# A change to a kernel

A Trainium2 kernel in raw Bass. Each change is traced through the code before it is run; then its result is given, and at the end why.

## The inputs

From the reference program:

~~~python
kernel_name = 'mk_adaln_d2_jaxref_r4_bd1af2'
~~~

The reference program's inputs, by name, type and shape:

~~~text
L0_attn_x: float32 [1, 4096, 256]
L0_attn_norm1_w: float32 [256]
L0_attn_Wq: float32 [256, 256]
L0_attn_Wk: float32 [256, 256]
L0_attn_Wv: float32 [256, 256]
L0_attn_beta_w: float32 [256, 1]
L0_attn_beta_b: float32 [1]
L0_attn_Wo: float32 [256, 256]
L0_attn_alpha_logit: float32 [256]
L0_attn_norm2_w: float32 [256]
L0_attn_w_gate: float32 [256, 512]
L0_attn_w_up: float32 [256, 512]
L0_attn_w_down: float32 [512, 256]
L0_ffn_router_W: float32 [2, 256, 6]
L0_ffn_router_b: float32 [2, 6]
L0_ffn_gate_bias: float32 [2, 6]
L0_ffn_exp_Wup: float32 [6, 256, 256]
L0_ffn_exp_bup: float32 [6, 256]
L0_ffn_exp_Wg: float32 [6, 256, 256]
L0_ffn_exp_bg: float32 [6, 256]
L0_ffn_exp_Wdown: float32 [6, 256, 256]
L0_ffn_exp_bdown: float32 [6, 256]
L0_ffn_share_Wup: float32 [256, 512]
L0_ffn_share_bup: float32 [512]
L0_ffn_share_Wg: float32 [256, 256]
L0_ffn_share_bg: float32 [256]
L0_ffn_share_Wdown: float32 [256, 256]
L0_ffn_share_bdown: float32 [256]
L0_ffn_norm_w: float32 [2, 256]
L0_c: float32 [1, 256]
L0_wmod: float32 [256, 1536]
L1_attn_beta: float32 [16]
L1_attn_Wq: float32 [256, 256]
L1_attn_bq: float32 [256]
L1_attn_Wk: float32 [256, 256]
L1_attn_bk: float32 [256]
L1_attn_Wv: float32 [256, 256]
L1_attn_bv: float32 [256]
L1_attn_Wo: float32 [256, 256]
L1_attn_bo: float32 [256]
L1_ffn_norm_weight: float32 [256]
L1_ffn_gate_w: float32 [8, 256]
L1_ffn_w1: float32 [8, 512, 256]
L1_ffn_b1: float32 [8, 512]
L1_ffn_w2: float32 [8, 256, 512]
L1_ffn_b2: float32 [8, 256]
L1_c: float32 [1, 256]
L1_wmod: float32 [256, 1536]
~~~

## The kernel

This version passes the check below. Parts that the changes do not touch are left out, as marked.

~~~python
import concourse.bass as bass
from concourse import mybir
from contextlib import ExitStack
F32, F32R, I32, BF16 = mybir.dt.float32, mybir.dt.float32r, mybir.dt.int32, mybir.dt.bfloat16
ALU, ACT = mybir.AluOpType, mybir.ActivationFunctionType
AX = mybir.AxisListType
P = 128
N, D = 4096, 256
KD = D // P
NT = N // P
TB = 512
NB = N // TB
# ... lines 13 to 23 left out
QB = BS // P
PICKS = 2
SLOT_TOP = PICKS * N
CLOSE_BUFS = 4
AHEAD = 6
LN_EPS, RMS_EPS = 1e-5, 1e-6
BIG = 3.0e38
COL = {}
_n = 0
for _name, _w in (("norm1", KD), ("norm2", KD), ("alpha", KD), ("norm3", KD), ("bq", KD), ("bk", KD), ("bv", KD),
                  ("hbeta", KD), ("c0", KD), ("c1", KD), ("bup", U0 * KD), ("bg", U0 * KD), ("b1", E1 * KH)):
    COL[_name] = _n
    _n += _w
NCOL = _n
ROW = {}
_n = 0
for _name, _w in (("norm_w", R0 * D), ("rb", R0 * E0), ("gb", R0 * E0), ("beta_b", 1)):
    ROW[_name] = _n
    _n += _w
NROW = _n
def blocks_of(experts):
    return PICKS * N // BS + experts - 1
NBB, NBD = blocks_of(E0), blocks_of(E1)
# ... lines 47 to 53 stand in the diff
for _name, _w in (("iota", P), ("iotaq", NQD), ("turn", COLS), ("before", P), ("p1", 1), ("thr", N // BS), ("blk", NBD), ("slot", NQD), ("reset", EP * NT), ("norm3", D)):
    DISP[_name] = slice(_n, _n + _w)
    _n += _w
NDISP = _n
def uses_of(count, ways, i):
    return (count - i + ways - 1) // ways
class Names(dict):
    def __getattr__(self, name):
        return self[name]
    def __setattr__(self, name, value):
        self[name] = value
class Signal:
    def __init__(self, sem, per=1, credit=0):
        self.sem, self.per, self.credit = sem, per, credit
    def at(self, t, k=None):
        return t * self.per + (self.credit + (self.per if k is None else k))
    def again(self, turns, per=None):
        return Signal(self.sem, self.per if per is None else per, self.credit + turns * self.per)
class Chain:
    def __init__(self, sem):
        self.sem, self.base, self.n = sem, 0, 0
    def loop(self, t, per):
        self.before, self.base, self.n, self.per = self.base + self.n, self.base + self.n + t * per, 0, per
# ... lines 77 to 79 left out
    def next(self):
        self.n += 1
        return self.base + self.n
def rsqrt(g, link, out, x, neg_half, scale, eps, floor=None):
# ... lines 84 to 106 left out
def mid(vec, n):
    return vec.unsqueeze(1).broadcast_to([P, n, vec.shape[1]])
def spread(cols, w):
    return cols.unsqueeze(2).broadcast_to([P, cols.shape[1], w])
# ... lines 111 to 446 left out
def a_vector(v, b, s, link):
# ... lines 448 to 502 left out
    def block(t, more, behind, last):
# ... lines 504 to 506 left out
        v.tensor_tensor(four(b.a[:, :]), four(B[4][:, :]), spread(b.beta[:, :], P), ALU.mult).then_inc(s.a.sem, 1)
        v.wait_ge(s.pt_ps.sem, s.pt_ps.at(t))
        v.tensor_tensor(four(b.pT[:, :]), four(B[5][:, :]), mid(b.upper, CT), ALU.mult).then_inc(s.pT.sem, 1)
        v.wait_ge(s.a.sem, s.a.at(t))
        v.tensor_tensor(four(b.tT[:, :]), four(b.a[:, :]), mid(b.mask0, CT), ALU.mult).then_inc(link.sem, 1)
        v.wait_ge(link.sem, link.next())
        v.tensor_tensor(four(b.xx[:, :]), mid(b.ident, CT), four(b.tT[:, :]), ALU.subtract).then_inc(s.x.sem, 1)
        v.wait_ge(s.aTm0.sem, s.aTm0.at(t))
        v.tensor_tensor(four(b.xT[:, :]), mid(b.ident, CT), four(b.aTm[0][:, :]), ALU.subtract).then_inc(s.xT.sem, 1)
# ... lines 516 to 531 left out
        v.tensor_tensor(four(b.tT[:, :]), four(b.xT[:, :]), spread(b.beta[:, :], P), ALU.mult).then_inc(s.tT.sem, 1)
# ... lines 533 to 536 left out
        for c in range(CT):
            v.wait_ge(s.dm_ps.sem, s.dm_ps.at(t, c + 1))
            v.wait_ge(s.m.sem, s.m.at(t, c))
            old, new = b.m[c % 2], b.m[1 - c % 2]
            v.tensor_tensor(new.rearrange("p k n -> p (k n)"), old.rearrange("p k n -> p (k n)"), B[7][:, :], ALU.add).then_inc(s.m.sem, 1)
# ... lines 542 to 593 left out
def a_gpsimd(g, b, s, link):
# ... lines 595 to 615 left out
    def block(t, more, behind, last):
# ... lines 617 to 619 left out
        for l in range(LEVELS):
# ... lines 621 to 624 left out
            g.tensor_tensor(four(b.aTm[l % 2][:, :]), four(b.aT[:, :]), mid(b.maskT[:, l, :], CT), ALU.mult).then_inc((s.aTm if l else s.aTm0).sem, 1)
# ... lines 626 to 644 left out
def routing_vector(v, b, s, link, kind):
    E = E1 if kind == "D" else E0
# ... lines 647 to 649 left out
    rank = mid(b.rank[:, 0:E], NT)
    if kind == "D":
        v.tensor_copy(z, g).then_inc(link.sem, 1)
        v.wait_ge(link.sem, link.next())
    else:
        row = ROW["gb"] + (kind == "B1") * E0
        v.tensor_tensor(z, g, mid(b.rows[:, row:row + E0], NT), ALU.add).then_inc(link.sem, 1)
        v.wait_ge(link.sem, link.next())
    for pick, gate in ((one, ga), (two, gb)):
# ... lines 659 to 667 left out
        v.tensor_tensor(t, z, spread(top, E), ALU.is_equal).then_inc(link.sem, 1)
# ... lines 669 to 673 left out
        v.tensor_tensor(pick, t, spread(top, E), ALU.is_equal).then_inc(link.sem, 1)
# ... lines 675 to 683 left out
    v.tensor_tensor(gb, gb, top, ALU.subtract).then_inc(s.gates[kind].sem, 1)
    v.wait_ge(s.gate_exp[kind].sem, s.gate_exp[kind].at(0))
# ... lines 686 to 693 left out
def routing_scalar(act, b, s, kind):
    act.wait_ge(s.gates[kind].sem, s.gates[kind].at(0))
    act.activation(b.r_ga[:, :], b.r_ga[:, :], ACT.Exp).then_inc(s.gate_exp[kind].sem, 1)
    act.activation(b.r_gb[:, :], b.r_gb[:, :], ACT.Exp).then_inc(s.gate_exp[kind].sem, 1)
class Step:
    def __init__(self, i, kind, n, load, fresh, before):
        self.i, self.kind, self.n, self.load, self.fresh, self.before = i, kind, n, load, fresh, before
        self.rnd = i // STEPS
        self.out = None if kind == "new" else i - (self.rnd + 1) * NB
        self.first_out = self.rnd * OUTS
        self.dense = kind != "sort"
        self.par, self.unit, self.k = i % 2, {"new": 0, "old": 1}.get(kind), n % NBB
class Round:
    def __init__(self, rnd):
        self.rnd, self.first, self.count = rnd, rnd * STEPS, STEPS
        order = [("new", t) for t in range(NB)] + [("old", t) for t in range(NB)] + [("sort", k) for k in range(NBB)]
        self.steps, users = [], {}
        for j, (kind, n) in enumerate(order):
            load = {"new": 0, "old": 1}.get(kind, 2 + n)
            i = self.first + j
            self.steps.append(Step(i, kind, rnd * (NBB if kind == "sort" else NB) + n, rnd * LB + load, load not in users, users.get(load - 2)))
            users[load] = self.steps[-1]
    def at(self, j):
        return self.steps[j] if 0 <= j < self.count else None
def turn_steps(rnd):
    turn = Round(rnd)
    for j in range(-1, turn.count):
        yield j, turn.at(j), turn.at(j + 1), turn.at(j + 2)
# ... lines 722 to 798 left out
def product_of(b, st):
    return b.shared[:, st.n % NB, :, :] if st.kind == "new" else b.gs
# ... lines 801 to 842 left out
def b_tensor(pe, b, s, r, rnd):
    B = b.bank
    part = lambda st, mat, k, c0, w: tuple(x[st.load % 2][:, mat * KD + k, c0:c0 + w] for x in (b.w_hi, b.w_lo))
    def turn(st):
        if st.kind == "new":
            pe.wait_ge(r.h.sem, r.h.at(st.n))
            src = lambda c, f: tile_of(b, st.n, c)[:, f * P:(f + 1) * P]
        elif st.kind == "old":
# ... lines 851 to 856 left out
        if st.i > rnd * STEPS:
            pe.wait_ge(r.gT_lo.sem, r.gT_lo.at(st.i - 1))
            if st.kind == "new":
# ... lines 860 to 881 left out
    def up(st):
        if st.fresh:
            pe.wait_ge(r.wu_lo.sem, r.wu_lo.at(st.load))
        if st.kind == "new":
# ... lines 886 to 910 left out
    def inverse(j):
        pe.wait_ge(r.hot_in.sem, r.hot_in.at(4 * rnd + j))
        pe.wait_ge(r.hot_turn.sem, r.hot_turn.at(4 * rnd + j))
        pe.wait_ge(r.hot_part.sem, r.hot_part.at(4 * rnd + j))
        for col in range(COLS // 4):
            ins = pe.matmul(B[6][:, 0:2 * NQB], b.hot_in[:, col, :], b.hot_id[:, col, :, :].rearrange("p a q -> p (a q)"), start=col == 0, stop=col == COLS // 4 - 1)
        ins.then_inc(r.inverse.sem, 1)
    for j, now, after, third in turn_steps(rnd):
        if now is None:
            turn(after)
            logits(after)
        if after is not None:
            gate(after)
        if third is not None:
            if j == COUNT_AT + 1:
                pe.wait_ge(r.ranked.sem, r.ranked.at(rnd))
            if INVERT_AT < j <= INVERT_AT + 4:
                pe.wait_ge(r.inverted.sem, r.inverted.at(4 * rnd + j - INVERT_AT - 1))
            turn(third)
        if after is not None:
            up(after)
        if now is not None and now.out is not None:
            down(now)
        if third is not None and third.kind == "new":
            logits(third)
        if j == COUNT_AT:
            pe.wait_ge(r.gT_lo.sem, r.gT_lo.at(third.i))
            counts()
        if INVERT_AT <= j < INVERT_AT + 4:
            pe.wait_ge(r.gT_lo.sem, r.gT_lo.at(third.i))
            inverse(j - INVERT_AT)
def b_scalar(act, b, s, r, rnd):
# ... lines 943 to 960 left out
    def taken(st):
        for f in range(KD):
# ... lines 963 to 966 left out
            if st.kind == "new":
# ... lines 968 to 970 left out
    def gated(st):
        for o in range(KD):
# ... lines 973 to 975 left out
            if st.out is None:
                if rnd == 1 and o == 0:
                    act.wait_ge(r.joined.sem, r.joined.at(st.n - NB))
# ... lines 979 to 981 left out
    def rounded_product(st):
        for o in range(KD):
            if st.kind == "old":
                act.wait_ge(r.joined.sem, r.joined.at(st.n, o + 1))
# ... lines 986 to 988 left out
            act.activation(b.m_hi[st.par][:, o, :], b.gs[:, o, :], ACT.Copy).then_inc(r.m_hi.sem, 1)
    def hot_part(j):
        act.wait_ge(r.hot_at.sem, r.hot_at.at(4 * rnd + j))
        act.activation(b.hot_id[:, :, 1, :], b.hot_at[:, :, :], ACT.Copy, scale=b.disp[:, DISP["p1"]]).then_inc(r.hot_part.sem, 1)
# ... lines 993 to 998 left out
    for j, now, after, third in turn_steps(rnd):
        if now is None:
            gate_weights(after)
            taken(after)
            up_weights(after)
        if third is not None and third.fresh:
            gate_weights(third)
        if after is not None:
            gated(after)
        if third is not None:
            taken(third)
            if third.fresh:
                up_weights(third)
        if after is not None:
            if after.out is not None:
                rounded_product(after)
            if after.fresh:
                down_weights(after)
# ... lines 1017 to 1020 left out
        if j == ROUTE_AT:
            routing_scalar(act, b, s, ("B0", "B1")[rnd])
        if INVERT_AT <= j < INVERT_AT + 4:
            hot_part(j - INVERT_AT)
# ... lines 1025 to 1055 left out
def b_vector(v, b, s, link, r, rnd):
# ... lines 1057 to 1094 left out
    def logits(st):
        v.wait_ge(r.logit_ps.sem, r.logit_ps.at(st.n))
        t, row = st.n % NB, ROW["rb"] + rnd * E0
        v.tensor_tensor(b.logits[:, t * CT:(t + 1) * CT, 0:E0], B[0][:, 0:CT * E0].rearrange("p (c e) -> p c e", c=CT),
                        mid(b.rows[:, row:row + E0], CT), ALU.add).then_inc(r.logits.sem, 1)
    def low(hi, lo, st, a, z):
        v.wait_ge(hi.sem, hi.at(st.load))
        v.tensor_tensor(b.w_lo_flat[st.load % 2][:, a:z], b.w_raw[st.load % 2][:, a:z], f32(b.w_hi_flat[st.load % 2][:, a:z]), ALU.subtract).then_inc(lo.sem, 1)
    def up_weights(st):
        low(r.wu_hi, r.wu_lo, st, 0, WM)
    def gate_weights(st):
        low(r.wg_hi, r.wg_lo, st, WM, 2 * WM)
    def down_weights(st):
        low(r.wd_hi, r.wd_lo, st, 2 * WM, 3 * WM)
    def taken(st):
        for f in range(KD):
            v.wait_ge(r.gT_hi.sem, r.gT_hi.at(st.i, f + 1))
            if st.kind == "new":
                v.wait_ge(r.hT.sem, r.hT.at(st.n, f + 1))
            v.tensor_tensor(b.gT_lo[st.par][:, f, :], B[6 + f][:, :], f32(b.gT_hi[st.par][:, f, :]), ALU.subtract).then_inc(r.gT_lo.sem, 1)
    def gated(st):
        for o in range(KD):
            v.wait_ge(r.sg.sem, r.sg.at(st.i, o + 1))
            v.wait_ge(r.up_ps.sem, r.up_ps.at(st.i, o + 1))
            gs = product_of(b, st)[:, o, :]
# ... lines 1120 to 1129 stand in the diff
    def send(st):
        if st.kind == "sort" and st.n >= 2:
            v.wait_ge(r.scattered[st.n % 2].sem, r.scattered[st.n % 2].at(st.n // 2 - 1))
        if st.kind == "old":
            v.wait_ge(r.row_kept[st.n % 2].sem, r.row_kept[st.n % 2].at(st.n // 2))
        for i in range(2):
            v.wait_ge(r.down_ps.sem, r.down_ps.at(st.out, i + 1))
            if st.dense:
                y = tile_of(b, st.n)[:, 2 * i * D:2 * (i + 1) * D]
                v.tensor_tensor(y, y, B[4 + i][:, :], ALU.add).then_inc(r.o.sem, 1)
            else:
                v.tensor_tensor(b.sent[st.n % 2][:, 2 * i:2 * i + 2, :], B[4 + i][:, :].rearrange("p (c n) -> p c n", c=2), mid(b.w_b2[st.n % 3], 2), ALU.add).then_inc(r.o.sem, 1)
    if rnd == 0:
        far(0)
        near(0)
        far(1)
        near(1)
        far(2)
    else:
        far(0)
        far(1)
# ... lines 1151 to 1153 left out
    for j, now, after, third in turn_steps(rnd):
        if now is None:
            gate_weights(after)
            taken(after)
            up_weights(after)
            logits(after)
        elif after is not None and after.kind == "new":
            logits(after)
        if third is not None:
            if third.fresh:
                gate_weights(third)
            taken(third)
            if third.fresh:
                up_weights(third)
        if after is not None:
            gated(after)
            if after.fresh:
                down_weights(after)
        if now is not None and now.out is not None:
            send(now)
        far(j + 4)
        near(j + 3)
        if j == ROUTE_AT:
            routing_vector(v, b, s, link, ("B0", "B1")[rnd])
            picked_vector(v, b, link, r, rnd)
        if j == COUNT_AT:
# ... lines 1180 to 1182 left out
        if INVERT_AT <= j < INVERT_AT + 4:
            inverted_vector(v, b, link, r, rnd, j - INVERT_AT)
            if j < INVERT_AT + 3:
                hot_vector(v, b, r, rnd, j - INVERT_AT + 1)
        if j == INVERT_AT + 3:
# ... lines 1188 to 1191 left out
def ranks_vector(v, b, link, r, rnd):
    E, nblk = E0, NBB
    table = lambda name: b.disp[:, DISP[name]]
# ... lines 1195 to 1197 left out
    v.tensor_tensor_scan(b.upto, table("reset")[:, 0:E * NT], tile, 0.0, ALU.mult, ALU.add).then_inc(link.sem, 1)
    v.wait_ge(link.sem, link.next())
    v.tensor_tensor(b.rank_of, b.upto, tile, ALU.subtract).then_inc(link.sem, 1)
    v.tensor_tensor(b.over, by_expert(b.upto)[:, :, NT - 1:NT].broadcast_to([P, E, N // BS]), mid(table("thr"), E), ALU.is_gt).then_inc(link.sem, 1)
# ... lines 1202 to 1209 left out
    v.tensor_tensor(b.past, spread(table("blk")[:, 0:nblk], E), mid(b.last_block, nblk), ALU.is_ge).then_inc(link.sem, 1)
    v.wait_ge(link.sem, link.next())
    v.wait_ge(r.ranked.sem, r.ranked.at(rnd))
    v.scalar_tensor_tensor(by_expert(b.rank_of), spread(b.first_block, NT), float(BS), by_expert(b.rank_of), ALU.mult, ALU.add).then_inc(link.sem, 1)
# ... lines 1214 to 1217 left out
    v.tensor_scalar(b.expert_i, b.expert_f, float(E - 1), float(NS), ALU.min, ALU.add).then_inc(r.expert.sem, 1)
def places_vector(v, b, link, r):
    E = E0
    one, two = b.r_one[:, :, 0:E0], b.r_two[:, :, 0:E0]
    by_expert = lambda ap: ap.rearrange("p (e t) -> p e t", e=E)
    for i, pick in enumerate((one, two)):
        v.tensor_tensor(b.where, pick.rearrange("p t e -> p e t"), by_expert(b.rank_of), ALU.mult).then_inc(link.sem, 1)
        v.wait_ge(link.sem, link.next())
        v.tensor_reduce(b.slot_f[:, i * NT:(i + 1) * NT], b.where.rearrange("p e t -> p t e"), AX.X, ALU.add).then_inc(link.sem, 1)
        v.wait_ge(link.sem, link.next())
    v.tensor_copy(b.slot_i, b.slot_f).then_inc(link.sem, 1)
    v.wait_ge(link.sem, link.next())
    v.tensor_scalar(b.in_i, b.slot_i, P - 1, None, ALU.bitwise_and).then_inc(link.sem, 1)
    v.tensor_scalar(b.at_i, b.slot_i, 7, None, ALU.logical_shift_right).then_inc(link.sem, 1)
    v.wait_ge(link.sem, link.next())
    v.tensor_copy(b.in_f, b.in_i).then_inc(link.sem, 1)
    v.wait_ge(link.sem, link.next())
    v.tensor_copy(b.at_f, b.at_i).then_inc(link.sem, 1)
    v.wait_ge(link.sem, link.next())
    v.wait_ge(link.sem, link.next())
def hot_vector(v, b, r, rnd, j):
# ... lines 1239 to 1246 stand in the diff
    if j == 0:
        v.tensor_copy(b.found, got).then_inc(r.inverted.sem, 1)
    else:
        v.wait_ge(r.inverted.sem, r.inverted.at(4 * rnd + j - 1))
        v.tensor_tensor(b.found, b.found, got, ALU.add).then_inc(r.inverted.sem, 1)
    v.wait_ge(r.inverted.sem, r.inverted.at(4 * rnd + j))
def index_vector(v, b, link, r):
    v.scalar_tensor_tensor(b.source, b.found[:, 0:NQB], float(P), b.found[:, NQB:2 * NQB], ALU.mult, ALU.add).then_inc(link.sem, 1)
    v.wait_ge(link.sem, link.next())
    v.tensor_scalar(b.gather_i, b.source, float(N - 1), None, ALU.add).then_inc(link.sem, 1)
    v.scalar_tensor_tensor(b.padding, b.source, 0.0, b.disp[:, DISP["slot"]][:, 0:NQB], ALU.is_equal, ALU.mult).then_inc(link.sem, 1)
    v.wait_ge(link.sem, link.next())
    v.tensor_scalar(b.gather_i, b.gather_i, N - 1, None, ALU.bitwise_and).then_inc(r.gather_at.sem, 1)
    v.wait_ge(link.sem, link.next())
    v.scalar_tensor_tensor(b.scatter_i, b.source, -1.0, b.padding, ALU.add, ALU.add).then_inc(r.scatter_at.sem, 1)
def b_gpsimd(g, b, s, r, dram, rnd):
    def rs(t):
        par = t % 2
        g.wait_ge(r.mv.sem, r.mv.at(t))
        absorb(g, b, par)
        g.tensor_scalar(b.p_rs[par][:, :], b.p_mv[par][:, :, 1:2].squeeze(2), 1.0, LN_EPS, ALU.mult, ALU.add).then_inc(r.var.sem, 1)
        g.wait_ge(r.var.sem, r.var.at(t))
        g.tensor_tensor(b.p_rs[par][:, :], b.p_rs[par][:, :], b.neg_half[:, 0:CT], ALU.pow).then_inc(r.rs.sem, 1)
    def hot(j):
# ... lines 1271 to 1276 stand in the diff
            g.wait_ge(r.gT_ps.sem, r.gT_ps.at(first_sort(kg - 4)))
        else:
            g.wait_ge(r.gT_ps.sem, r.gT_ps.at(rnd * STEPS + 2 * NB - 1))
        for c in range(QB):
            q = k * QB + c
            g.indirect_dma_start(b.got[:, kg % 4, c, :], None, dram.rows[rnd], bass.IndirectOffsetOnAxis(b.gather_i[:, q:q + 1], 0)).then_inc(r.gathered[kg % 4].sem, 16)
    def scatters(k):
        kg = rnd * NBB + k
        g.wait_ge(r.o.sem, r.o.at(sort_out(kg)))
        for c in range(QB):
            q = k * QB + c
            g.indirect_dma_start(dram.kept[rnd], bass.IndirectOffsetOnAxis(b.scatter_i[:, q:q + 1], 0), b.sent[kg % 2][:, c, :], None).then_inc(r.scattered[kg % 2].sem, 16)
    for t in range(NB):
        if rnd == 0:
# ... lines 1291 to 1300 stand in the diff
        if k + AHEAD < NBB:
            gathers(k + AHEAD)
        scatters(k)
def bias_table_vector(v, b, link, raw, tmp):
    v.tensor_copy(tmp.bitcast(F32R), raw).then_inc(link.sem, 1)
    v.wait_ge(link.sem, link.next())
    v.tensor_scalar(raw, raw, b.ident[:, 1:2], None, ALU.mult).then_inc(link.sem, 1)
    v.wait_ge(link.sem, link.next())
    v.tensor_scalar(b.row_sign[:, :], b.ident[:, 1:2], -2.0, 1.0, ALU.mult, ALU.add).then_inc(link.sem, 1)
    v.wait_ge(link.sem, link.next())
    v.scalar_tensor_tensor(b.bias_all[:, :], tmp, b.row_sign[:, :], raw, ALU.mult, ALU.add).then_inc(link.sem, 1)
    v.wait_ge(link.sem, link.next())
def softplus_scale_vector(v, b, s, link):
    v.wait_ge(s.head_scale.sem, s.head_scale.at(0))
    v.tensor_scalar(b.c_scale[:, :], b.c_scale[:, :], DH ** -0.5, None, ALU.mult).then_inc(link.sem, 1)
    v.wait_ge(link.sem, link.next())
    for j, name in enumerate(("bq", "bk")):
        v.tensor_tensor(b.c_bias[:, j * KD:(j + 1) * KD], b.cols[:, COL[name]:COL[name] + KD], b.c_scale[:, :], ALU.mult).then_inc(link.sem, 1)
        v.wait_ge(link.sem, link.next())
def close_sync(sp, b, s, r, d, dram):
    for par in range(2):
        sp.wait_ge(r.scattered[par].sem, r.scattered[par].at((2 * NBB - 1 - par) // 2))
# ... lines 1323 to 1427 left out
def m_vector(v, b, s, link, r, p, m):
# ... lines 1429 to 1470 left out
    def divide(t):
# ... lines 1472 to 1478 left out
        for i in range(2):
            n = b.c_num[:, 2 * i:2 * i + 2, :]
            v.tensor_tensor(heads(n), heads(B[6 + i][:, :].rearrange("p (c n) -> p c n", c=2)), spread(b.c_den[:, 2 * i * HEADS:(2 * i + 2) * HEADS], DH), ALU.mult).then_inc(m.num.sem, 1)
        v.wait_ge(m.rden.sem, m.rden.at(t))
        for i in range(2):
            n = b.c_num[:, 2 * i:2 * i + 2, :]
            v.wait_ge(m.num.sem, m.num.at(t, i + 1))
            v.tensor_tensor(heads(n), heads(n), spread(b.c_rden[:, 2 * i * HEADS:(2 * i + 2) * HEADS], DH), ALU.mult).then_inc(m.out.sem, 1)
    def project(t):
        if t >= 1:
            v.wait_ge(m.x.sem, m.x.at(t - 1))
        for i in range(2):
            v.wait_ge(m.o_ps.sem, m.o_ps.at(t, i + 1))
            v.tensor_tensor(b.c_o[:, 2 * i:2 * i + 2, :], B[5 - i][:, :].rearrange("p (c n) -> p c n", c=2), mid(b.c_bo, 2), ALU.add).then_inc(m.o_taken.sem, 1)
# ... lines 1493 to 1593 left out
def d_prep_vector(v, b, s, r):
# ... lines 1595 to 1614 left out
    def normalise(t):
# ... lines 1616 to 1620 left out
        for c in range(CT):
            v.scalar_tensor_tensor(b.p_xn[par][:, c, :], b.p_h[par][:, c, :], b.p_rs2[par][:, c:c + 1], b.disp[:, DISP["norm3"]],
# ... lines 1623 to 1703 left out
def dispatch_vector(v, b, s, link, r, E, nblk):
    nq = nblk * QB
    one, two = b.r_one[:, :, 0:E], b.r_two[:, :, 0:E]
    table = lambda name: b.disp[:, DISP[name]]
# ... lines 1708 to 1711 left out
    v.tensor_tensor_scan(b.upto, table("reset")[:, 0:E * NT], tile, 0.0, ALU.mult, ALU.add).then_inc(link.sem, 1)
    v.wait_ge(link.sem, link.next())
    v.tensor_tensor(b.rank_of, b.upto, tile, ALU.subtract).then_inc(link.sem, 1)
    v.tensor_tensor(b.over, by_expert(b.upto)[:, :, NT - 1:NT].broadcast_to([P, E, N // BS]), mid(table("thr"), E), ALU.is_gt).then_inc(link.sem, 1)
# ... lines 1716 to 1724 left out
    v.tensor_tensor(b.past, spread(table("blk")[:, 0:nblk], E), mid(b.last_block, nblk), ALU.is_ge).then_inc(link.sem, 1)
    v.wait_ge(link.sem, link.next())
    v.scalar_tensor_tensor(by_expert(b.rank_of), spread(b.first_block, NT), float(BS), by_expert(b.rank_of), ALU.mult, ALU.add).then_inc(link.sem, 1)
    v.wait_ge(link.sem, link.next())
    v.tensor_reduce(b.expert_f, b.past, AX.X, ALU.add).then_inc(link.sem, 1)
    v.wait_ge(link.sem, link.next())
    v.wait_ge(link.sem, link.next())
    v.tensor_scalar(b.expert_i, b.expert_f, float(E - 1), None, ALU.min).then_inc(r.expert.sem, 1)
    for i, pick in enumerate((one, two)):
        v.tensor_tensor(b.where, pick.rearrange("p t e -> p e t"), by_expert(b.rank_of), ALU.mult).then_inc(link.sem, 1)
        v.wait_ge(link.sem, link.next())
        v.tensor_reduce(b.slot_f[:, i * NT:(i + 1) * NT], b.where.rearrange("p e t -> p t e"), AX.X, ALU.add).then_inc(link.sem, 1)
        v.wait_ge(link.sem, link.next())
    v.tensor_copy(b.slot_i, b.slot_f).then_inc(link.sem, 1)
    v.wait_ge(link.sem, link.next())
    v.tensor_scalar(b.in_i, b.slot_i, P - 1, None, ALU.bitwise_and).then_inc(link.sem, 1)
    v.tensor_scalar(b.at_i, b.slot_i, 7, None, ALU.logical_shift_right).then_inc(link.sem, 1)
    v.wait_ge(link.sem, link.next())
    v.tensor_copy(b.in_f, b.in_i).then_inc(link.sem, 1)
    v.wait_ge(link.sem, link.next())
    v.tensor_copy(b.at_f, b.at_i).then_inc(link.sem, 1)
    v.wait_ge(link.sem, link.next())
    v.wait_ge(link.sem, link.next())
    for par in range(2):
        v.wait_ge(r.row_kept[par].sem, r.row_kept[par].at(NB // 2 - 1))
# ... lines 1750 to 1757 stand in the diff
    v.scalar_tensor_tensor(b.source, b.found[:, 0:nq], float(P), b.found[:, nq:2 * nq], ALU.mult, ALU.add).then_inc(link.sem, 1)
    v.wait_ge(link.sem, link.next())
    v.tensor_scalar(b.gather_i, b.source, float(N - 1), None, ALU.add).then_inc(link.sem, 1)
    v.scalar_tensor_tensor(b.padding, b.source, 0.0, table("slot")[:, 0:nq], ALU.is_equal, ALU.mult).then_inc(link.sem, 1)
    v.wait_ge(link.sem, link.next())
    v.tensor_scalar(b.gather_i, b.gather_i, N - 1, None, ALU.bitwise_and).then_inc(r.gather_at.sem, 1)
    v.wait_ge(link.sem, link.next())
    v.scalar_tensor_tensor(b.scatter_i, b.source, -1.0, b.padding, ALU.add, ALU.add).then_inc(r.scatter_at.sem, 1)
def dispatch_tensor(pe, b, r, E, nblk):
    nq = nblk * QB
    pe.wait_ge(r.picked.sem, r.picked.at(0))
    flat_picked = b.picked.rearrange("p e t -> p (e t)")
    pe.matmul(b.bank[0][:, 0:E * NT], b.before, flat_picked, start=True, stop=True)
    pe.matmul(b.bank[1][:, 0:E * NT], b.every, flat_picked, start=True, stop=True).then_inc(r.counted.sem, 1)
    for j in range(4):
        pe.wait_ge(r.hot_in.sem, r.hot_in.at(j))
        pe.wait_ge(r.hot_turn.sem, r.hot_turn.at(j))
        pe.wait_ge(r.hot_part.sem, r.hot_part.at(j))
        for col in range(j * COLS // 4, (j + 1) * COLS // 4):
            ins = pe.matmul(b.bank[2][:, 0:2 * nq], b.hot_in[:, col, :], b.hot_id[:, col, :, :].rearrange("p a q -> p (a q)"), start=col == 0, stop=col == COLS - 1)
    ins.then_inc(r.inverse.sem, 1)
def dispatch_scalar(act, b, r):
    for j in range(4):
        cs = slice(j * COLS // 4, (j + 1) * COLS // 4)
        act.wait_ge(r.hot_at.sem, r.hot_at.at(j))
        act.activation(b.hot_id[:, cs, 1, :], b.hot_at[:, cs, :], ACT.Copy, scale=b.disp[:, DISP["p1"]]).then_inc(r.hot_part.sem, 1)
def dispatch_gpsimd(g, b, r, nblk):
    for j in range(4):
        cs = slice(j * COLS // 4, (j + 1) * COLS // 4)
        g.wait_ge(r.hot_at.sem, r.hot_at.at(j))
        g.tensor_tensor(b.hot_id[:, cs, 0, :], b.hot_at[:, cs, :], spread(b.disp[:, DISP["turn"]][:, cs], nblk * QB), ALU.mult).then_inc(r.hot_turn.sem, 1)
# ... lines 1789 to 1814 left out
def d_gpsimd(g, b, r, rows, kept):
    def gathers(k):
        par = k % 4
        if k >= 4:
            g.wait_ge(r.gT_ps.sem, r.gT_ps.at(k - 4))
        for c in range(QB):
            g.indirect_dma_start(b.got[par][:, c, :], None, rows, bass.IndirectOffsetOnAxis(b.gather_i[:, k * QB + c:k * QB + c + 1], 0)).then_inc(r.gathered[par].sem, 16)
# ... lines 1822 to 1827 left out
    g.wait_ge(r.gather_at.sem, r.gather_at.at(0))
    for k in range(AHEAD):
        gathers(k)
    g.wait_ge(r.scatter_at.sem, r.scatter_at.at(0))
    for k in range(NBD):
        if k + AHEAD < NBD:
            gathers(k + AHEAD)
# ... lines 1835 to 1921 left out
def d_vector(v, b, r):
# ... lines 1923 to 1938 left out
    def send(k):
        if k >= 2:
            v.wait_ge(r.scattered[k % 2].sem, r.scattered[k % 2].at(k // 2 - 1))
        for i in range(2):
            v.wait_ge(r.down_ps.sem, r.down_ps.at(k, i + 1))
            v.tensor_tensor(b.sent[k % 2][:, 2 * i:2 * i + 2, :], B[4 + i][:, :].rearrange("p (c n) -> p c n", c=2), mid(b.w_b2[k % 4], 2), ALU.add).then_inc(r.o.sem, 1)
# ... lines 1945 to 1980 left out
def program(nc, d, out):
    ctx = ExitStack()
    with ctx:
        b = Names()
        b.gpsimd, b.scalar = nc.gpsimd, nc.scalar
        def sb(scope, name, shape, dt=F32):
            return scope.enter_context(nc.sbuf_tensor(name, shape, dt))[(slice(None),) * len(shape)]
        def signal(name, per=1, credit=0):
            return Signal(ctx.enter_context(nc.semaphore(name)), per, credit)
        def signals(prefix, table):
            return {name: signal(prefix + name, *(spec if isinstance(spec, tuple) else (spec,))) for name, spec in table.items()}
# ... lines 1992 to 2034 left out
                b.sg = sb(late, "a_sg", [P, KH, TB])
                b.mm_hi = sb(late, "a_mm_hi", [P, KH, TB], F32R)
                b.mm_lo = sb(late, "a_mm_lo", [P, KH, TB], F32R)
        s_table = signals("", dict(load_small=80, load_x0=16, load_x=16, a_scaled=1, a_hi_done=1, set=1, alpha_e=1, h1_kept=1, stored=16, a_w=len(A_MATS), stats=CT, mv=CT, rs1=1, xn=CT, h1=CT, ss1=CT,
                               rs2=1, hn=CT, hT_ps=KD, hT_hi=KD, hT_lo=KD, k_ps=CT, kss=CT, rk=1, k=CT, beta_e=CT, v_ps=KD, q_ps=KD, av=KD,
                               ema=KD, qT=KD, vtok_ps=2, vtok=2, kT_ps=KD, kT=KD, g_ps=1, pt_ps=1, a=1, pT=1, aT_ps=1, aT=1, aTm0=1, aTm=LEVELS - 1,
                               x=LEVELS - 1, xT=LEVELS, ax_ps=LEVELS - 1, ax=LEVELS - 1, xax_ps=LEVELS - 2, xaxT_ps=LEVELS - 1, tT=1, wT_ps=KD, wT=KD,
                               u_ps=CT, u=CT, dm_ps=CT, m=(CT, 1), oT_ps=1, oT_hi=KD, oT_lo=KD, wo_ps=2, xa=2, ss2=CT, rs3=1, hn2=CT,
                               h2T_ps=KD, h2T_hi=KD, h2T_lo=KD, gate_ps=KH, up_ps=KH, sg=KH, mm=KH, mm_hi=KH, mm_lo=KH, down_ps=2, y=(2, 1),
                               gy=CT, x_done=CT))
        s = Names(**s_table)
        s.load_a = [signal("load_" + name, 16) for name, _, _, _ in A_MATS]
        s.silu_c = [signal(f"silu_c{i}") for i in range(2)]
        s.silu_rep = [signal(f"silu_rep{i}", KD) for i in range(2)]
        s.load_wmod = [signal(f"load_wmod{i}", 16) for i in range(2)]
        s.mod_ps = [signal(f"mod_ps{i}", 3) for i in range(2)]
        s.mod_raw = [signal(f"mod_raw{i}", 3) for i in range(2)]
        s.mod = [signal(f"mod{i}") for i in range(2)]
        after_a = ctx.enter_context(ExitStack())
        b.rank = sb(after_a, "rank", [P, EP])
        b.row_sign = sb(after_a, "row_sign", [P, 1])
        b.ones_r = sb(after_a, "ones_r", [P, P], F32R)
# ... lines 2057 to 2062 stand in the diff
        b.p_rs, b.p_rs2, b.p_ss = ([sb(after_a, f"p_{n}{i}", [P, CT]) for i in range(2)] for n in ("rs", "rs2", "ss"))
        def dispatch_buffers(scope, name, E, nblk):
            n = name + "_"
            nq = nblk * QB
            b.gather_i, b.scatter_i, b.expert_i = (sb(scope, n + what, [P, w], I32) for what, w in (("gather_i", nq), ("scatter_i", nq), ("expert_i", nblk)))
            b.picked = sb(scope, n + "picked", [P, E, NT], BF16)
            b.upto, b.rank_of = sb(scope, n + "upto", [P, E * NT]), sb(scope, n + "rank_of", [P, E * NT])
            b.over = sb(scope, n + "over", [P, E, N // BS])
# ... lines 2071 to 2077 stand in the diff
            b.hot_in, b.hot_at = sb(scope, name + "_hot_in", [P, cols, P], BF16), sb(scope, name + "_hot_at", [P, cols, nq], BF16)
            b.hot_id = sb(scope, name + "_hot_id", [P, cols, 2, nq], BF16)
        with ExitStack() as sc:
            b.bias_all = sb(sc, "bias_all", [P, D], F32R)
            b.w_raw = [sb(sc, f"w_raw{i}", [P, 3 * WM]) for i in range(2)]
            b.w_hi_flat, b.w_lo_flat = ([sb(sc, f"w_{n}{i}", [P, 3 * WM], F32R) for i in range(2)] for n in ("hi", "lo"))
            b.w_hi, b.w_lo = ([w[:, :].rearrange("p (m n) -> p m n", n=D) for w in ws] for ws in (b.w_hi_flat, b.w_lo_flat))
            b.w_cols, b.w_b2 = ([sb(sc, f"w_{n}{i}", [P, w]) for i in range(3)] for n, w in (("cols", 2 * KD), ("b2", D)))
            b.got = sb(sc, "got", [P, 4, QB, D])
            b.back = [b.got[:, 2 * i:2 * i + 2, :, :] for i in range(2)]
            b.gT_hi, b.gT_lo = ([sb(sc, f"{n}{i}", [P, KD, BS], F32R) for i in range(2)] for n in ("gT_hi", "gT_lo"))
            b.p_hT = sb(sc, "p_hT", [P, KD, TB])
            b.bias_cols = sb(sc, "bias_cols", [P, U0, 2 * KD])
            b.gs = sb(sc, "gs", [P, KD, BS])
            b.up_turned = b.got.rearrange("p a c n -> p (a c n)").rearrange("p (e n) -> p e n", e=U0)
            dispatch_buffers(sc, "b", E0, NBB)
            with ExitStack() as fold:
                b.gate_raw = sb(fold, "gate_raw", [P, U0 - NS + 1, WM])
            b.m_hi, b.m_lo = ([sb(sc, f"{n}{i}", [P, KD, BS], F32R) for i in range(2)] for n in ("m_hi", "m_lo"))
            with ExitStack() as over:
                b.sent = [sb(over, f"sent{i}", [P, QB, D]) for i in range(2)]
                b.junk = sb(over, "junk", [P, 2, D])
            hot_buffers(sc, "b", NQB, COLS // 4)
            b.shared = sb(sc, "shared", [P, NB, KD, TB])
# ... lines 2102 to 2116 left out
        with ExitStack() as sc:
# ... lines 2118 to 2128 left out
            with ExitStack() as e:
                hot_buffers(e, "d", NQD, COLS)
# ... lines 2131 to 2136 left out
        b_table = dict(stats=(CT, NB), mv=(CT, NB), var=(1, 3 * NB), rs=(1, 3 * NB), xn=(CT, 2 * NB), h=(CT, 2 * NB), gT_ps=(KD, 2 * STEPS), gT_hi=(KD, 2 * STEPS),
                       gT_lo=(KD, 2 * STEPS), hT=(KD, 2 * NB), logit_ps=(1, 2 * NB), logits=(1, 2 * NB), wu_hi=(1, 2 * LB), wu_lo=(1, 2 * LB), wg_hi=(1, 2 * LB),
                       wg_lo=(1, 2 * LB), wd_hi=(1, 2 * LB), wd_lo=(1, 2 * LB), up_ps=(KD, 2 * STEPS), folded=(1, U0), bias_folded=(1, 1), gate_ps=(KD, 2 * STEPS),
                       sg=(KD, 2 * STEPS), m=(KD, 2 * STEPS), m_hi=(KD, 2 * OUTS), m_lo=(KD, 2 * OUTS), down_ps=(2, 2 * OUTS), o=(2, 2 * OUTS), joined=(KD, 2 * NB),
                       picked=(1, 2), counted=(1, 2), ranked=(1, 2), expert=(1, 2), hot_at=(1, 8), hot_in=(1, 8), hot_turn=(1, 8), hot_part=(1, 8),
                       inverse=(1, 8), inverted=(1, 8), gather_at=(1, 2), scatter_at=(1, 2), weighed=(CT, 2 * NB), mixed=(CT, 2 * NB), added=(1, 2 * NB), ss=(CT, 2 * NB),
# ... lines 2143 to 2159 left out
        rc = Names(**{name: s_table[old].again(NB, per) for name, (old, per) in dict(
# ... lines 2161 to 2173 left out
        internal = lambda name, n: nc.dram_tensor(name, (n, D), F32, kind="Internal").ap()
        dram = Names(x=internal("b_x", N), folded=nc.dram_tensor("b_folded", (U0, P, WM), F32, kind="Internal").ap(), bias_cols=nc.dram_tensor("b_bias_cols", (U0, P, 2 * KD), F32, kind="Internal").ap(),
                     rows=[internal(f"b_rows{i}", N) for i in range(R0)], kept=[internal(f"b_kept{i}", SLOT_TOP + NBB * BS) for i in range(R0)])
        def sync_b(sp):
# ... lines 2178 to 2185 left out
            for i, kind in enumerate(("B0", "B1")):
                sp.dma_start(b.router[kind][:, :, :], d["router"][i].rearrange("(k p) e -> p k e", p=P)).then_inc(s.load_b.sem, 16)
            sp.dma_start(b.router["D"][:, :, :], d["gate_w"].rearrange("(k p) e -> p k e", p=P)).then_inc(s.load_b.sem, 16)
            sp.dma_start(b.disp, d["disp"]).then_inc(s.load_b.sem, 16)
            sp.wait_ge(s.zeroed.sem, s.zeroed.at(0))
            for row in range(2):
                sp.dma_start(bB.junk[row:row + 1, 0, :], d["b_share"]).then_inc(s.load_b.sem, 16)
            for rnd in range(R0):
                b_sync(sp, bB, s, rb, d, dram, rnd)
            close_sync(sp, bC, s, rb, d, dram)
        def gpsimd_b(g, link):
            g.wait_ge(s.x_done.sem, s.x_done.at(last))
            g.memset(bB.junk[:, 0, :], 0.0).then_inc(s.zeroed.sem, 1)
            for rnd in range(R0):
                b_gpsimd(g, bB, s, rb, dram, rnd)
        def scalar_b(act):
            fold_scalar(act, bB, rb)
            act.wait_ge(s.x_done.sem, s.x_done.at(last))
            for rnd in range(R0):
                b_scalar(act, bB, s, rb, rnd)
        def vector_b(v, link):
            v.wait_ge(s.x_done.sem, s.x_done.at(last))
            v.wait_ge(s.load_b.sem, s.load_b.at(0))
            v.tensor_copy(b.ones_r[:, :], b.ones[:, :]).then_inc(link.sem, 1)
            v.wait_ge(link.sem, link.next())
# ... lines 2211 to 2216 stand in the diff
            bias_table_vector(v, bB, link, bB.junk[:, 0, :], bB.junk[:, 1, :])
            fold_vector(v, bB, rb)
            for rnd in range(R0):
                b_vector(v, bB, s, link, rb, rnd)
        def tensor_b(pe):
            fold_tensor(pe, bB, rb)
            pe.wait_ge(s.x_done.sem, s.x_done.at(last))
            for rnd in range(R0):
                b_tensor(pe, bB, s, rb, rnd)
        def gpsimd_c(g, link):
            m_gpsimd(g, bC, rb, rp, rc)
        def scalar_c(act):
            m_scalar(act, bC, s, rb, rp, rc)
        def vector_c(v, link):
            m_vector(v, bC, s, link, rb, rp, rc)
        def tensor_c(pe):
            m_tensor(pe, bC, s, rb, rp, rc)
        d_table = dict(stats=("stats", CT), mv=("mv", CT), var=("var", 1), rs=("rs", 1), xn=("xn", CT), h=("h", CT), ss=("ss", CT), var2=("wu_hi", 1),
                       rs2=("wu_lo", 1), hn=("weighed", CT), gh=("mixed", CT), xh=("added", CT), hT_ps=("hT", KD), hT=("folded", KD), logit_ps=("logit_ps", 1), logits=("logits", 1),
                       picked=("picked", 1), counted=("counted", 1), expert=("expert", 1), hot_at=("hot_at", 1), hot_in=("hot_in", 1), hot_turn=("hot_turn", 1),
                       hot_part=("hot_part", 1), inverse=("inverse", 1), gather_at=("gather_at", 1), scatter_at=("scatter_at", 1), gT_ps=("gT_ps", KD), gT_hi=("gT_hi", KD),
                       gT_lo=("gT_lo", KD), w1_hi=("wg_hi", 1), w1_lo=("wg_lo", 1), w2_hi=("wd_hi", 1), w2_lo=("wd_lo", 1), up_ps=("up_ps", KH), m=("m", KH), m_hi=("m_hi", KH),
                       m_lo=("m_lo", KH), down_ps=("down_ps", 2), o=("o", 2), weighed=("bias_folded", CT), mixed=("gate_ps", CT), gated=("sg", CT), summed=("x", CT))
        rd = Names(**{name: after_b(old, per) for name, (old, per) in d_table.items()})
# ... lines 2241 to 2359 left out
def dispatch_tables(norm):
# ... lines 2361 to 2363 left out
    parts = {"iota": rows(p), "iotaq": rows(np.arange(NQD)), "turn": rows(np.arange(COLS)), "before": (p[:, None] < p[None, :]).astype(np.float32),
             "p1": (p + 1.0)[:, None], "thr": rows(np.arange(N // BS) * BS), "blk": rows(np.arange(NBD)),
             "slot": SLOT_TOP + 1.0 + P * np.arange(NQD)[None, :] + p[:, None], "reset": rows(np.tile(np.arange(NT) > 0, EP)), "norm3": rows(norm)}
    return np.concatenate([parts[n] for n in DISP], axis=1).astype(np.float32)
def laid_out(i):
# ... lines 2369 to 2401 left out
    w["disp"] = dispatch_tables(i["L1_ffn_norm_weight"])
    w["w_gate"], w["w_up"], w["w_down"] = g("w_gate"), g("w_up"), g("w_down")
    return {k: np.ascontiguousarray(v) for k, v in w.items()}
def kernel(**inputs):
# ... lines 2406 to 2410 left out
    d = {k[3:]: nc.dram_tensor(k, v.shape, mybir.dt.from_np(v.dtype), kind="ExternalInput").ap() for k, v in arrays.items()}
    out = nc.dram_tensor("out_x", (N, D), F32, kind="ExternalOutput").ap()
# ... lines 2413 to 2415 left out
~~~

## The check

Each version is built for the chip and then run in the instruction-level simulator with its race detector on. The run must end, and the outputs must be finite and agree with the reference within bounds. A version can fail by a data race, a semaphore race, a deadlock, NaN or inf, wrong values, a read of memory that it has not written, or a refusal by the build. The simulator fills memory that was never written with NaN and refuses most reads of bytes that still belong to an earlier tile.

## Change 1, to the kernel above

~~~diff
--- before.py
+++ after.py
@@ -47,7 +47,7 @@
 NQB, NQD = NBB * QB, NBD * QB
 STEPS, LB, WM = 2 * NB + NBB, 2 + NBB, KD * D
 OUTS = STEPS - NB
-ROUTE_AT, COUNT_AT, INVERT_AT = NB - 1, NB, NB + 1
+ROUTE_AT, COUNT_AT, INVERT_AT = NB - 2, NB - 1, NB
 COLS = PICKS * NT
 DISP = {}
 _n = 0
@@ -1120,10 +1120,6 @@
             v.scalar_tensor_tensor(gs, B[o][:, :], b_bias(b, st, 0, o), gs, ALU.add, ALU.mult).then_inc(r.m.sem, 1)
         if st.out is None:
             return
-        if st.kind == "old":
-            for o in range(KD):
-                v.wait_ge(r.m.sem, r.m.at(st.i, o + 1))
-                v.tensor_tensor(b.gs[:, o, :], b.gs[:, o, :], b.shared[:, st.n % NB, o, :], ALU.add).then_inc(r.joined.sem, 1)
         for o in range(KD):
             v.wait_ge(r.m_hi.sem, r.m_hi.at(st.out, o + 1))
             v.tensor_tensor(b.m_lo[st.par][:, o, :], b.gs[:, o, :], f32(b.m_hi[st.par][:, o, :]), ALU.subtract).then_inc(r.m_lo.sem, 1)
@@ -1239,8 +1235,8 @@
     cs = slice(j * COLS // 4, (j + 1) * COLS // 4)
     if j:
         v.wait_ge(r.inverse.sem, r.inverse.at(4 * rnd + j - 1))
-    v.tensor_tensor(b.hot_at[:, :, :], mid(b.disp[:, DISP["iotaq"]][:, 0:NQB], COLS // 4), spread(b.at_f[:, cs], NQB), ALU.is_equal).then_inc(r.hot_at.sem, 1)
-    v.tensor_tensor(b.hot_in[:, :, :], mid(b.disp[:, DISP["iota"]], COLS // 4), spread(b.in_f[:, cs], P), ALU.is_equal).then_inc(r.hot_in.sem, 1)
+    v.tensor_tensor(b.hot_at[:, :, :], mid(b.iotaq[:, 0:NQB], COLS // 4), spread(b.at_f[:, cs], NQB), ALU.is_equal).then_inc(r.hot_at.sem, 1)
+    v.tensor_tensor(b.hot_in[:, :, :], mid(b.iota, COLS // 4), spread(b.in_f[:, cs], P), ALU.is_equal).then_inc(r.hot_in.sem, 1)
 def inverted_vector(v, b, link, r, rnd, j):
     v.wait_ge(r.inverse.sem, r.inverse.at(4 * rnd + j))
     got = b.bank[6][:, 0:2 * NQB]
@@ -1271,6 +1267,10 @@
         cs = slice(j * COLS // 4, (j + 1) * COLS // 4)
         g.wait_ge(r.hot_at.sem, r.hot_at.at(4 * rnd + j))
         g.tensor_tensor(b.hot_id[:, :, 0, :], b.hot_at[:, :, :], spread(b.disp[:, DISP["turn"]][:, cs], NQB), ALU.mult).then_inc(r.hot_turn.sem, 1)
+    def join(st):
+        for o in range(KD):
+            g.wait_ge(r.m.sem, r.m.at(st.i, o + 1))
+            g.tensor_tensor(b.gs[:, o, :], b.gs[:, o, :], b.shared[:, st.n % NB, o, :], ALU.add).then_inc(r.joined.sem, 1)
     def gathers(k):
         kg = rnd * NBB + k
         if k >= 4:
@@ -1291,10 +1291,16 @@
             rs(t)
         else:
             rms_gpsimd(g, b, r, 0, t)
-    for j in range(4):
-        hot(j)
-    g.wait_ge(r.gather_at.sem, r.gather_at.at(rnd))
-    for k in range(AHEAD):
+    for j, now, after, third in turn_steps(rnd):
+        if third is not None and third.kind == "sort" and third.k == 0:
+            g.wait_ge(r.gather_at.sem, r.gather_at.at(rnd))
+            for k in range(4):
+                gathers(k)
+        if after is not None and after.kind == "old":
+            join(after)
+        if COUNT_AT <= j < COUNT_AT + 4:
+            hot(j - COUNT_AT)
+    for k in range(4, AHEAD):
         gathers(k)
     g.wait_ge(r.scatter_at.sem, r.scatter_at.at(rnd))
     for k in range(NBB):
@@ -1750,8 +1756,8 @@
     v.wait_ge(r.xh.sem, r.xh.at(NB - 1))
     for j in range(4):
         cs = slice(j * COLS // 4, (j + 1) * COLS // 4)
-        v.tensor_tensor(b.hot_at[:, cs, :], mid(table("iotaq")[:, 0:nq], COLS // 4), spread(b.at_f[:, cs], nq), ALU.is_equal).then_inc(r.hot_at.sem, 1)
-        v.tensor_tensor(b.hot_in[:, cs, :], mid(table("iota"), COLS // 4), spread(b.in_f[:, cs], P), ALU.is_equal).then_inc(r.hot_in.sem, 1)
+        v.tensor_tensor(b.hot_at[:, cs, :], mid(b.iotaq[:, 0:nq], COLS // 4), spread(b.at_f[:, cs], nq), ALU.is_equal).then_inc(r.hot_at.sem, 1)
+        v.tensor_tensor(b.hot_in[:, cs, :], mid(b.iota, COLS // 4), spread(b.in_f[:, cs], P), ALU.is_equal).then_inc(r.hot_in.sem, 1)
     v.wait_ge(r.inverse.sem, r.inverse.at(0))
     v.tensor_copy(b.found, b.bank[2][:, 0:2 * nq]).then_inc(link.sem, 1)
     v.wait_ge(link.sem, link.next())
@@ -2057,6 +2063,7 @@
         b.router = {kind: sb(after_a, "router_" + kind, [P, KD, E1 if kind == "D" else E0]) for kind in ("B0", "B1", "D")}
         b.disp = sb(after_a, "disp", [P, NDISP])
         b.before, b.every = sb(after_a, "before", [P, P], BF16), sb(after_a, "every", [P, P], BF16)
+        b.iota, b.iotaq = sb(after_a, "iota", [P, P], BF16), sb(after_a, "iotaq", [P, NQD], BF16)
         b.logits, b.r_z, b.r_t, b.r_one, b.r_two = (sb(after_a, n, [P, NT, EP]) for n in ("logits", "r_z", "r_t", "r_one", "r_two"))
         b.r_top, b.r_ga, b.r_gb = (sb(after_a, "r_" + n, [P, NT]) for n in ("top", "ga", "gb"))
         b.p_stats, b.p_mv = ([sb(after_a, f"p_{n}{i}", [P, CT, w]) for i in range(2)] for n, w in (("stats", 6), ("mv", 2)))
@@ -2071,7 +2078,8 @@
             b.n_blocks, b.first_block, b.last_block = (sb(scope, n + what, [P, E]) for what in ("n_blocks", "first_block", "last_block"))
             b.past, b.expert_f = sb(scope, n + "past", [P, nblk, E]), sb(scope, n + "expert_f", [P, nblk])
             b.where = sb(scope, n + "where", [P, E, NT])
-            b.slot_f, b.in_f, b.at_f = (sb(scope, n + what, [P, COLS]) for what in ("slot_f", "in_f", "at_f"))
+            b.slot_f = sb(scope, n + "slot_f", [P, COLS])
+            b.in_f, b.at_f = (sb(scope, n + what, [P, COLS], BF16) for what in ("in_f", "at_f"))
             b.slot_i, b.in_i, b.at_i = (sb(scope, n + what, [P, COLS], I32) for what in ("slot_i", "in_i", "at_i"))
             b.found, b.source, b.padding = (sb(scope, n + what, [P, w]) for what, w in (("found", 2 * nq), ("source", nq), ("padding", nq)))
         def hot_buffers(scope, name, nq, cols):
@@ -2211,6 +2219,10 @@
             v.tensor_copy(b.before, b.disp[:, DISP["before"]]).then_inc(link.sem, 1)
             v.wait_ge(link.sem, link.next())
             v.tensor_copy(b.every, b.ones[:, :]).then_inc(link.sem, 1)
+            v.wait_ge(link.sem, link.next())
+            v.tensor_copy(b.iota, b.disp[:, DISP["iota"]]).then_inc(link.sem, 1)
+            v.wait_ge(link.sem, link.next())
+            v.tensor_copy(b.iotaq, b.disp[:, DISP["iotaq"]][:, 0:NQD]).then_inc(link.sem, 1)
             v.wait_ge(link.sem, link.next())
             v.tensor_scalar(bB.junk[:, 0, :], bB.junk[:, 0, :], float(NS), None, ALU.mult).then_inc(link.sem, 1)
             v.wait_ge(link.sem, link.next())
~~~

### Trace

**Step 1: the hunks in order.**
- Constants: with NB = 4096/512 = 8, `ROUTE_AT, COUNT_AT, INVERT_AT` go from 7, 8, 9 to 6, 7, 8.
- `gated`: the VectorE add of `b.shared` into `b.gs` for "old" steps goes, with its `r.m` waits and `r.joined` increments.
- `hot_vector`: reads `b.iotaq` and `b.iota` instead of slices of `b.disp`.
- `b_gpsimd`: new `join(st)` does the add on GpSimd and increments `r.joined`.
- `b_gpsimd` body: the four `hot` calls, the `gather_at` wait, gathers 0 to 3 and the joins move into a `turn_steps` loop. Gathers 4 and 5 follow it.
- `dispatch_vector`: same table swap for D.
- Allocation: bf16 `iota` [P,128] and `iotaq` [P,NQD]; `in_f` and `at_f` become bf16.
- `vector_b`: two copies fill the new tables, each with a `link` increment and wait.

**Step 2: new tables.** Who writes `b.iota` and `b.iotaq` before the first read? `vector_b` copies them from `b.disp` after `v.wait_ge(s.load_b.sem, s.load_b.at(0))`, ahead of every `b_vector` call. Two increments are paired with two `link.next()` waits, so the chain stays level. They are allocated beside `b.before`, which the D functions also use, so they have the same scope.

**Step 3: precision.** `in_i` is masked by P-1, so it is 0 to 127. `at_i` is slot >> 7, a column below NQB or NQD. The printed lines omit E0 and E1, but these counts are QB·(8192/BS + experts − 1), near a hundred at QB = 4 with a few experts. bf16 holds integers to 256 exactly. `is_equal` runs in fp32 internally, and its output was already bf16. The copies int32 to bf16 are VectorE casts in SBUF. Values are unchanged.

**Step 4: link count in `places_vector`.** Two increments (`in_i`, `at_i`) are followed by one wait, so the chain trails by one. The doubled wait after the `at_f` copy catches up, so `at_f` is complete before `hot_vector`.

**Step 5: routing one step earlier.** Does j = 6 have all logits? TensorE runs `logits(third)` for step 7 at j = 5. VectorE runs `logits(after)` for step 7 at the top of j = 6, and `routing_vector` comes at the end of j = 6. Scalar calls `routing_scalar` at the same j. In round 1, are round 0 gates still needed? The last `far(7)` is at j = 3 and `near(7)` at j = 4, and step 7's logits depend on their results. The overwrite comes later.

**Step 6: counts and inversion.** At j = 7 TensorE's third is step 9, which is "old", so no new `logits` follows; it waits `gT_lo.at(third.i)` before `counts()`. At j = 8 it waits `ranked` before `turn(10)`. `inverse(0)` at j = 8 follows `gT_lo` of step 10, and `turn(11)` at j = 9 waits `inverted.at(4 * rnd + 0)`. The last, `inverse(3)`, is at j = 11; `turn(14)` at j = 12 waits `inverted` 3. Bank 6 is guarded at each end. The bodies of `counts` and VectorE's j == COUNT_AT branch are left out, but all their guards move with the constants.

**Step 7: who waits for the join?** Scalar's `rounded_product` waits `r.joined.at(st.n, o + 1)` before writing `m_hi`. The removed VectorE waits were `r.m.at(st.i, o + 1)`. VectorE now reads `b.gs` for `m_lo` after `v.wait_ge(r.m_hi.sem, ...)`. The chain is VectorE m, GpSimd join (waits `r.m`), Scalar `m_hi` (waits `joined`), VectorE `m_lo`. Both the read-after-write and the in-place write on `gs` are ordered.

**Step 8: `b.shared` reads.** Join reads the product of new step t, written by VectorE under an earlier `r.m` value than the one waited for; VectorE is strict FIFO. For the overwrite in round 1, Scalar waits `r.joined.at(st.n - NB)` at o = 0: for n = 8 that is both joins of n = 0. VectorE's later write follows `sg`. The increment now comes from the actual reader, so the guard still covers it.

**Step 9: `joined` counts.** GpSimd adds KD = 2 per old step, n = 0..7 then 8..15, in order. All printed increments of `joined` now belong to one engine. The two joins of a step touch disjoint `o` halves, and each core keeps its own partitions across the two operands, so the Trainium skill's stale-read case between Pool instructions does not arise. Operands are fp32 in SBUF, which is legal for GpSimd.

**Step 10: GpSimd order, first joins.** Can the queue block itself? The `rs`/`rms` loop needs VectorE only up to about j = 4. GpSimd j = 7: `join(8)`, then `hot(0)`. VectorE j = 7: `gated(8)` emits m, waits `m_hi` (needs join 8), and later the count work emits `hot_at` (the call is in left-out lines; the diff leaves it in the j == COUNT_AT place, as `hot_vector` there is the only remaining source of quarter 0). Orders agree.

**Step 11: middle trip, j = 10.** GpSimd: `join(11)`, then `hot(3)`. VectorE: `gated(11)`, `inverted_vector(2)`, `hot_vector(3)`. Scalar: `rounded_product(11)`, `hot_part(2)`. TensorE: `up(11)`, `down(10)`, `inverse(2)`. `hot_turn` for quarter 2 came from GpSimd at j = 9, fed by VectorE's `hot_vector(2)` at j = 9. No cycle.

**Step 12: gathers, j = 14.** Third is step 16, sort k = 0. `gather_at` was raised around VectorE j = 11. Gathers 0 to 3 wait `gT_ps` of step 15, which TensorE turns at j = 13, needing joins only through 13. VectorE at j = 14 runs `taken(16)` before `gated(15)`, so it needs gather 0 before m(15) appears. GpSimd issues the gathers before `join(15)`, which waits m(15). The opposite order would deadlock; this one does not. Gathers 4 and 5 wait on the turns of sort steps 0 and 1 and come after the last join.

**Step 13: `got` versus `back`.** `b.back` aliases `b.got`. The gathers still wait the turn of step 15, the last old step, exactly as before. The rows are left-out stores; that same wait still precedes the gather.

**Step 14: hot buffers over `sent`.** `hot_buffers(sc, ...)` follows the closing of `over`, so they alias `sent`. Round 1 writes `hot_at` at j = 7, after round 1's new tiles. That those wait round 0's scatters is in left-out lines; `close_sync` shows only the later form. The shift of one step stays behind step 7's logits, which need every mixed tile.

**Step 15: space.** Growth is 256 B plus 2·NQD bytes, and `in_f` with `at_f` give back 256 B. The total cannot be formed from the printed lines.

**Step 16: weighing.** No fault was found. The riskiest new access is GpSimd's in-place add on `b.gs`, closed by `act.wait_ge(r.joined.sem, r.joined.at(st.n, o + 1))` and the `m_hi` wait. The riskiest order, gathers against `join(15)`, is closed by the gathers standing first at j = 14. Remaining doubt lies in left-out lines. The forecast is a pass.

Verdict before the run: it passes the check (chance of passing: 84 in 100).

### Result

The version passed the check. It also gave the right result on a Trainium2 chip.

## Why change 1 passed

A near version deadlocked:

~~~text
DeadlockException: Deadlock detected!
simulate(): machine quiescent with 10 timeline(s) still parked — deadlock:
  Core 0: PE waits for PL, PL waits for ACT, ACT waits for PE.
  The program has branches, so an instruction said to be still to come may never run.
  Core 0: PE is stuck at I-15062 (EventSemaphore, just before kernel.py:863): moe_gathered0 (Sem212) is 0 and must be >= 64. PL I-2785 (DMACopy, kernel.py:1282) would add 16, but comes 4 instructions after I-2778, where PL is stuck; 67 more instructions would add to it.
[cut]
~~~

From that version to this one (the hunks that bear on the fault; 6 others are left out):

~~~diff
--- before.py
+++ after.py
@@ -1293,10 +1293,13 @@
             rms_gpsimd(g, b, r, 0, t)
     for j, now, after, third in turn_steps(rnd):
+        if third is not None and third.kind == "sort" and third.k == 0:
+            g.wait_ge(r.gather_at.sem, r.gather_at.at(rnd))
+            for k in range(4):
+                gathers(k)
         if after is not None and after.kind == "old":
             join(after)
         if COUNT_AT <= j < COUNT_AT + 4:
             hot(j - COUNT_AT)
-    g.wait_ge(r.gather_at.sem, r.gather_at.at(rnd))
-    for k in range(AHEAD):
+    for k in range(4, AHEAD):
         gathers(k)
     g.wait_ge(r.scatter_at.sem, r.scatter_at.at(rnd))
~~~

The most fragile place is the end of the old steps in `b_gpsimd`, at j = 14, where `third` is the first sort step, 16, and `after` is the last old step, 15. TensorE runs `turn(third)` before `up(after)`, so turn 16 needs the gathered rows before `up(15)` is issued. VectorE's `m` for step 15 waits `r.up_ps`, and `taken(16)` stands ahead of it as well. `join(15)` waits `r.m`. So the gathers must precede `join(15)` on the in-order GpSimd queue, and the test `third.kind == "sort" and third.k == 0` with `gathers(k)` stands above `join(after)`.

The near version issued every gather after the whole loop. Its message has PE at `moe_gathered0`, 0 where 64 is needed, that is QB = 4 gathers of 16, while PL's `DMACopy` I-2785 comes behind I-2778, where PL is stuck. The semaphore of I-2778 is not printed. Likely it is the `r.m` wait of `join(15)`. PL waits for ACT is then likely reached through VectorE, parked in `taken(16)` on `r.gT_hi`, while ACT waits for turn 16 from PE. The rule comes from the code's order and the message. The hoisted gathers wait only `gather_at` and the turn of step 15, which TensorE issues at j = 13.

The trace in hindsight. The forecast was right, and for the real reason. Step 12 decided it: it states that gathers issued after `join(15)` would deadlock, which is what the near run did, though it gives only VectorE's `taken(16)` and leaves out TensorE's `turn(16)` ahead of `up(15)`. One count there is off: "needing joins only through 13". By the printed waits turn 15 needs `gT_lo` of step 14, which VectorE makes at j = 12 before `gated(13)`, so joins through 12 suffice. Step 3 assumed QB = 4, and the message's 64 confirms it. Steps 6, 10, 13 and 14 leaned on left-out lines: the COUNT_AT branch, the first `hot_vector` call, the stores of the rows, and the guard of the buffers over `sent`. The passing run raised no fault in any of them.

To carry over. When work is moved onto an in-order queue that also issues gathers, find the step where another engine needs the gather before it produces what the moved work waits for, and check that the gather stands first on that queue.
